# Block matching, gated DCT filtering, normalisation and a 5x5 convolution per image

A Trainium2 kernel in Tile, and a series of changes to it. Each change is traced through the code, then its result is given.

For each image the kernel normalises `x`, scores 25 window offsets per pixel, keeps the eight best, gathers those pixels by one-hot matmuls, runs three pointwise and depthwise layers, multiplies by a DCT, projects back, normalises again and applies a banded 5x5 convolution. The step loop makes passes `i` = 3, 2, 1, 0; the search for the next image is cut into generator tasks in queues `D`, `A` and `P`, advanced in each pass by `tick`, `run("A")` and `run("P")`. `manual_schedule(engines=ORDERED)` keeps PE, DVE and ACT in code order, and Tile grants slots and semaphores. In `depthwise_t` row group `r` writes bank `e = (r - dy + 1) % 4`, so two tap groups put different row tiles into one bank; each later group waits, through `add_manual_dep`, on an ACT copy of a matmul that follows the earlier group. The Trainium skill's page "TensorE: Matmul & The Clock Gate" states that matmuls complete in program order, so that copy shows the earlier group has finished.

## The inputs

The reference program's inputs, by name, type and shape:

~~~text
x: float32 [8, 32, 128, 128]
L0_conv_dct_w: float32 [256, 8, 1, 1]
L0_conv_w1: float32 [256, 256, 1, 1]
L0_conv_w2: float32 [256, 1, 3, 3]
L0_conv_w3: float32 [256, 256, 1, 1]
L0_conv_w4: float32 [256, 1, 3, 3]
L0_conv_w5: float32 [256, 256, 1, 1]
L0_conv_w6: float32 [256, 1, 3, 3]
L0_conv_inv_dct_w: float32 [256, 8, 1, 1]
L0_conv_agg_w: float32 [32, 256, 1, 1]
L1_conv_kernel: float32 [5, 5]
~~~

## The kernel

This version passes the check below.

~~~python
from collections import deque
from contextlib import ExitStack
import concourse.bass as bass
import concourse.tile as tile
from concourse import mybir
from concourse._compat import with_exitstack
SYNC = mybir.DependencyInfo(mybir.DependencyClass.Sync, mybir.DependencyReason.DATA)
F32 = mybir.dt.float32
BF16 = mybir.dt.bfloat16
U32 = mybir.dt.uint32
AF = mybir.ActivationFunctionType
ALU = mybir.AluOpType
ORDERED = {mybir.EngineType.PE, mybir.EngineType.DVE, mybir.EngineType.Activation}
P = 128
C, K, H, W = 32, 8, 128, 128
CK = C * K
NO = 25
R = 8
NS = H // R
TW = 12
NT = 11
QW = TW + 4
HR = 38
HX = W + 4
EPS = 1e-5
C_ID = 2
C_B = 132
C_G = C_B + 152
C_G2 = C_G + 128
C_M32 = C_G2 + 32
C_M16 = C_M32 + 32
C_Q = C_M16 + 16
C_BASE = C_Q + 1
C_N = C_BASE + 4
@with_exitstack
def bm3d_conv_preact(
    ctx: ExitStack,
    tc: tile.TileContext,
    x: bass.AP,
    dct_w: bass.AP,
    w1: bass.AP,
    w2: bass.AP,
    w3: bass.AP,
    w4: bass.AP,
    w5: bass.AP,
    w6: bass.AP,
    inv_w: bass.AP,
    agg_w: bass.AP,
    k5: bass.AP,
    consts: bass.AP,
    out: bass.AP,
):
    nc = tc.nc
    NB = x.shape[0]
    const = ctx.enter_context(tc.tile_pool(name="const", bufs=1))
    cst = const.tile([P, C_N], F32, name="cst")
    nc.sync.dma_start(cst, consts)
    ident = cst[:, C_ID : C_ID + P]
    lw1 = const.tile([P, 2, CK], F32, name="lw1")
    lw3 = const.tile([P, 2, CK], F32, name="lw3")
    lw5 = const.tile([P, 2, CK], F32, name="lw5")
    ldct = const.tile([P, 2, P], F32, name="ldct")
    lagg = const.tile([P, 2, C], F32, name="lagg")
    dwd = const.tile([P, 3, 3, 4, 3, C], F32, name="dwd")
    tb = [const.tile([P, 4, 3, W], F32, name=f"t{i}") for i in range(3)]
    tv = [const.tile([P, R + 2, W + 2], F32, name=f"tv{i}") for i in range(3)]
    for t in tv:
        nc.gpsimd.memset(t, 0.0)
    dwv = const.tile([P, 3, 9], F32, name="dwv")
    for n, w in enumerate((w2, w4, w6)):
        nc.sync.dma_start(dwv[:, n], w[P:CK].rearrange("p o a b -> p (o a b)"))
    band = const.tile([P, 5, P], F32, name="band")
    ones = const.tile([C, P], F32, name="ones")
    nc.gpsimd.memset(ones, 1.0)
    neg = const.tile([P, 60], F32, name="neg")
    nc.vector.memset(neg, 0.0)
    nc.vector.tensor_copy(neg[:, 28:32], cst[:, C_B + 24 : C_B + 24 + P : 32])
    nplace = const.tile([P, 1], F32, name="nplace")
    nc.vector.tensor_scalar(nplace, cst[:, C_Q : C_Q + 1], -1.0, None, op0=ALU.mult)
    fenced = const.tile([P, 1], F32, name="fenced")
    inner = const.tile([P, 2], F32, name="inner")
    for i in range(2):
        nc.vector.tensor_reduce(
            inner[:, i : i + 1],
            cst[:, C_M32 + 3 * i : C_M32 + C : 4],
            axis=mybir.AxisListType.X,
            op=ALU.add,
        )
    nc.vector.tensor_scalar(inner, inner, -1.0, 1.0, op0=ALU.mult, op1=ALU.add)
    with tc.tile_pool(name="setup", bufs=1) as sp, tc.tile_pool(
        name="setup_ps", bufs=2, space=bass.MemoryType.PSUM
    ) as spp:
        dwt = sp.tile([P, 3, 4, 9], F32, name="dwt")
        for n, w in enumerate((w2, w4, w6)):
            for g in range(4):
                nc.sync.dma_start(
                    dwt[C * g : C * (g + 1), n],
                    w[:P].rearrange("(q c) o a b -> c q (o a b)", c=C),
                )
            for dy in range(3):
                nc.vector.tensor_tensor(
                    dwd[:, n, dy],
                    cst[:, C_M32 : C_M32 + C]
                    .unsqueeze(1)
                    .unsqueeze(1)
                    .to_broadcast([P, 4, 3, C]),
                    dwt[:, n, :, 3 * dy : 3 * dy + 3].unsqueeze(3).to_broadcast([P, 4, 3, C]),
                    ALU.mult,
                )
        wide = {}
        for name, w in (("w1", w1), ("w3", w3), ("w5", w5)):
            t = sp.tile([P, 2, CK], F32, name=f"nat_{name}", tag=f"nat_{name}")
            nc.sync.dma_start(t, w.rearrange("(m p) i a b -> p m (i a b)", p=P))
            if name == "w1":
                nat, t = t, sp.tile([P, 2, CK], F32, name="w1_kc")
                for m in range(2):
                    nc.vector.tensor_copy(
                        t[:, m].rearrange("p (k c) -> p k c", c=C),
                        nat[:, m].rearrange("p (c k) -> p k c", k=K),
                    )
            wide[name] = t
        for name, dst in (("w1", lw1), ("w3", lw3), ("w5", lw5)):
            for g in range(2):
                ps = spp.tile([P, CK], F32, name=f"ps_{name}_{g}", tag="ps")
                for m in range(2):
                    src = wide[name][:, m, g * P : (g + 1) * P]
                    nc.tensor.transpose(ps[:, m * P : (m + 1) * P], src, ident)
                nc.scalar.copy(dst[:, g], ps)
        dq = sp.tile([P, 2, K], F32, name="dq")
        for k in range(K):
            for m in range(2):
                nc.sync.dma_start(
                    dq[16 * k : 16 * (k + 1), m],
                    dct_w.rearrange("(m c i) k a b -> k m c (i a b)", m=2, i=K)[k, m],
                )
        m16 = sp.tile([P, 16], F32, name="m16")
        nc.vector.tensor_add(
            m16, cst[:, C_M32 : C_M32 + 16], cst[:, C_M32 + 16 : C_M32 + C]
        )
        for m in range(2):
            nc.vector.tensor_tensor(
                ldct[:, m].rearrange("p (c i) -> p c i", i=K),
                m16.unsqueeze(2).to_broadcast([P, 16, K]),
                dq[:, m].unsqueeze(1).to_broadcast([P, 16, K]),
                ALU.mult,
            )
        iv = sp.tile([P, 2, K], F32, name="iv")
        nc.sync.dma_start(iv, inv_w.rearrange("(m p) k a b -> p m (k a b)", p=P))
        ag = sp.tile([C, CK], F32, name="ag")
        nc.sync.dma_start(ag, agg_w.rearrange("c i a b -> c (i a b)"))
        for m in range(2):
            ib = sp.tile([P, P], F32, name=f"ib_{m}", tag="ib")
            nc.vector.tensor_tensor(
                ib.rearrange("p (c k) -> p c k", k=K),
                cst[:, C_M16 : C_M16 + 16].unsqueeze(2).to_broadcast([P, 16, K]),
                iv[:, m].unsqueeze(1).to_broadcast([P, 16, K]),
                ALU.mult,
            )
            ps = spp.tile([P, C], F32, name=f"ps_ag_{m}", tag="ps")
            nc.tensor.transpose(ps, ag[:, m * P : (m + 1) * P], ident[:C, :C])
            agt = sp.tile([P, C], F32, name=f"agt_{m}", tag="agt")
            nc.scalar.copy(agt, ps)
            ps2 = spp.tile([P, C], F32, name=f"ps_ia_{m}", tag="ps")
            nc.tensor.matmul(ps2, ib, agt, start=True, stop=True)
            nc.scalar.copy(lagg[:, m], ps2)
        kb = sp.tile([P, 25], F32, name="kb")
        nc.sync.dma_start(kb, k5.rearrange("a b -> (a b)").partition_broadcast(P))
        for dx in range(5):
            nc.vector.tensor_scalar(
                band[:, dx], cst[:, 0:P], kb[:, dx : dx + 1], None, op0=ALU.mult
            )
            for i in range(1, 5):
                nc.vector.scalar_tensor_tensor(
                    band[:, dx],
                    cst[:, i : i + P],
                    kb[:, 5 * i + dx : 5 * i + dx + 1],
                    band[:, dx],
                    op0=ALU.mult,
                    op1=ALU.add,
                )
    keep = ctx.enter_context(tc.tile_pool(name="keep", bufs=1))
    xnp = ctx.enter_context(tc.tile_pool(name="xn", bufs=1))
    xbp = ctx.enter_context(tc.tile_pool(name="xb", bufs=2))
    accp = ctx.enter_context(tc.tile_pool(name="acc", bufs=1))
    work = ctx.enter_context(tc.tile_pool(name="work", bufs=2))
    dram = ctx.enter_context(
        tc.tile_pool(name="dram", bufs=2, space=bass.MemoryType.DRAM)
    )
    ps_dw = ctx.enter_context(
        tc.tile_pool(name="ps_dw", bufs=1, space=bass.MemoryType.PSUM)
    )
    ps_x = ctx.enter_context(
        tc.tile_pool(name="ps_x", bufs=3, space=bass.MemoryType.PSUM)
    )
    ps_d = ctx.enter_context(
        tc.tile_pool(name="ps_d", bufs=1, space=bass.MemoryType.PSUM)
    )
    dsum = keep.tile([P, R + 2, W + 2], F32, name="dsum")
    nc.gpsimd.memset(dsum, 0.0)
    xtd, xbd, idxd, x1d, stats = {}, {}, {}, {}, {}
    queues = {"D": deque(), "A": deque(), "P": deque()}
    PAIR = 1.7
    pairs = [0]
    def push(task):
        want = next(task, None)
        if want:
            queues[want[0]].append((want[1], task))
    def run(which, credit=1e9):
        q, took = queues[which], 0.0
        for _ in range(len(q) if which != "D" else 1000):
            i = next((i for i, (c, _) in enumerate(q) if c != PAIR or pairs[0] < 2), None)
            if i is None or took >= credit:
                break
            cost, task = q[i]
            del q[i]
            took += cost
            pairs[0] += cost == PAIR
            push(task)
        if which == "P":
            pairs[0] = 0
        return took
    def inverse_std(dst, var, tmp):
        nc.vector.tensor_scalar(tmp, var, EPS, None, op0=ALU.add)
        yield "A", 0
        nc.scalar.activation(tmp, tmp, AF.Sqrt)
        yield "D", 0.1
        nc.vector.reciprocal(dst, tmp)
    def group_stats(mv, name):
        lhsT = cst[:, C_G : C_G + P]
        mr = work.tile([P, 2], F32, name=f"mr_{name}", tag="mr")
        tmp = work.tile([P, 2], F32, name=f"tmp_{name}", tag="stmp")
        yield "P", 0
        pm = ps_x.tile([P, 512], F32, name=f"pm_{name}", tag="x")
        nc.tensor.matmul(pm[:, 0:1], lhsT, mv[:, 0:1], start=True, stop=True)
        nc.scalar.copy(mr[:, 0:1], pm[:, 0:1])
        yield "D", 0.3
        nc.vector.tensor_sub(tmp[:, 0:1], mv[:, 0:1], mr[:, 0:1])
        nc.vector.scalar_tensor_tensor(
            tmp[:, 1:2], tmp[:, 0:1], tmp[:, 0:1], mv[:, 1:2], op0=ALU.mult, op1=ALU.add
        )
        yield "P", 0
        pv = ps_x.tile([P, 512], F32, name=f"pv_{name}", tag="x")
        nc.tensor.matmul(pv[:, 0:1], lhsT, tmp[:, 1:2], start=True, stop=True)
        nc.scalar.copy(tmp[:, 0:1], pv[:, 0:1])
        yield "D", 0.2
        yield from inverse_std(mr[:, 1:2], tmp[:, 0:1], tmp[:, 0:1])
        return mr
    def prep(b):
        xn = xnp.tile([P, HR, HX], F32, name=f"xn_{b}", tag="xn")
        for rg in range(4):
            s = slice(C * rg, C * (rg + 1))
            lo = 32 * rg - 3
            a, z = max(lo, 0), min(lo + HR, H)
            nc.sync.dma_start(xn[s, a - lo : z - lo, 2 : 2 + W], x[b, :, a:z, :])
            for r in range(HR):
                y = lo + r
                if y < 0 or y >= H:
                    y = min(max(y, 0), H - 1)
                    nc.sync.dma_start(
                        xn[s, r : r + 1, 2 : 2 + W], x[b, :, y : y + 1, :]
                    )
        yield "P", 0
        yield "D", 5.5
        st = work.tile([P, 8, 6], F32, name=f"st_{b}", tag="st")
        for i in range(8):
            nc.vector.bn_stats(
                st[:, i], xn[:, 3 + 4 * i : 7 + 4 * i, 2 : 2 + W]
            )
        mv = work.tile([P, 2], F32, name=f"mv_{b}", tag="mv")
        nc.vector.bn_aggr(mv, st.rearrange("p a b -> p (a b)"))
        yield "A", 0
        nc.scalar.copy(xn[:, :, 0:2], xn[:, :, 2:3].to_broadcast([P, HR, 2]))
        nc.scalar.copy(
            xn[:, :, 2 + W :], xn[:, :, 1 + W : 2 + W].to_broadcast([P, HR, 2])
        )
        mr = yield from group_stats(mv, f"a{b}")
        nc.vector.tensor_scalar(
            xn, xn, mr[:, 0:1], mr[:, 1:2], op0=ALU.subtract, op1=ALU.mult
        )
        push(sources(b, xn))
        idx = work.tile([P, 4, 8, K, 4], U32, name=f"idx_{b}", tag="idx", bufs=1)
        left = [32]
        for i in range(5):
            nr = 8 if i < 4 else 2
            wc = W // 2 if i < 4 else W
            halves = [W // wc]
            for x0 in range(0, W, wc):
                pd = ps_d.tile([P, 512], F32, name=f"pd_{b}_{i}_{x0}", tag="pd")
                seen = set()
                for o2 in range(13, NO, 2):
                    yield "D", PAIR
                    push(
                        squares(b, i, pd, seen, xn, o2, 8 * i + 2, nr, x0, wc, halves, idx, left)
                    )
    def sources(b, xn):
        xl = dram.tile([H, W, C], F32, name=f"xl_{b}", tag="xl")
        for r in range(0, 32, 4):
            yield "P", 0
            pt = ps_x.tile([P, 4, P], F32, name=f"px_{b}_{r}", tag="x")
            for q in range(4):
                nc.tensor.transpose(pt[:, q], xn[:, 3 + r + q, 2 : 2 + W], ident)
            xs = work.tile([P, 4, P], F32, name=f"xs_{b}_{r}", tag="xs")
            nc.scalar.copy(xs, pt)
            for q in range(4):
                nc.gpsimd.dma_start(
                    xl.rearrange("(g r) x c -> r x g c", g=4)[r + q],
                    xs[:, q].rearrange("p (g c) -> p g c", c=C),
                )
        xt = xtd[b] = dram.tile([H, QW, NT, C], F32, name=f"xtd_{b}", tag="xtd")
        for j in range(QW):
            ta, tz = (1 if j < 2 else 0), (NT if j < 10 else NT - 1)
            xa = TW * ta + j - 2
            nc.gpsimd.dma_start(
                xt[:, j, ta:tz], xl[:, xa : xa + TW * (tz - ta - 1) + 1 : TW]
            )
        for ja, jz, t, at in ((0, 2, 0, 0), (10, QW, NT - 1, W - 1)):
            nc.gpsimd.dma_start(
                xt[:, ja:jz, t], xl[:, at : at + 1].to_broadcast([H, jz - ja, C])
            )
    def squares(b, i, pd, seen, xn, o2, a, nr, x0, wc, halves, idx, left):
        ds = []
        for e in range(2):
            o = o2 + e
            dy, dx = o // 5 - 2, o % 5 - 2
            cs, n = x0 - max(dx, 0) + 2, wc + abs(dx)
            df = work.tile([P, R + 2, 66], F32, name=f"df_{b}_{i}_{x0}_{o}", tag="df", bufs=4)
            if n * (nr + dy) > (R + 2) * 66:
                raise ValueError("df")
            d = df.rearrange("p r c -> p (r c)")[:, : (nr + dy) * n].rearrange(
                "p (r c) -> p r c", c=n
            )
            nc.vector.tensor_sub(
                d,
                xn[:, a - dy : a + nr, cs : cs + n],
                xn[:, a : a + nr + dy, cs + dx : cs + dx + n],
            )
            k = (o2 - 13) // 2
            ds.append((2 if e == 0 else 0, k + e, dy, max(dx, 0), d))
            ds.append((1 if e else 3, 5 - k, 0, max(-dx, 0), d))
        yield "A", 0
        nc.scalar.activation(ds[0][4], ds[0][4], AF.Square)
        nc.scalar.activation(ds[2][4], ds[2][4], AF.Square)
        yield "P", 0
        for j, at, r0, c0, d in ds:
            nc.tensor.matmul(
                pd[C * j : C * (j + 1), : nr * wc],
                neg[:, 28 - 4 * at : 60 - 4 * at],
                d[:, r0 : r0 + nr, c0 : c0 + wc],
                start=j not in seen,
                stop=o2 == 23,
                skip_group_check=True,
            )
            seen.add(j)
        if o2 < 23:
            return
        if i and x0 == 0:
            nc.scalar.copy(dsum[:, 0:2, 1 : 1 + W], dsum[:, 8:10, 1 : 1 + W])
        if i == 0:
            cuts = [(0, 1, inner[:, 0:1]), (1, nr, 1.0)]
        elif i == 4:
            cuts = [(0, 1, 1.0), (1, 2, inner[:, 1:2])]
        else:
            cuts = [(0, nr, 1.0)]
        for u, v, scale in cuts:
            nc.scalar.activation(
                dsum[:, 2 + u : 2 + v, 1 + x0 : 1 + x0 + wc],
                pd[:, u * wc : v * wc].rearrange("p (r w) -> p r w", w=wc),
                AF.Copy,
                scale=scale,
            )
        halves[0] -= 1
        if halves[0]:
            return
        yield "D", 4.6
        j0 = 2 if i == 0 else 0
        nj = (2 if i == 4 else 8) - j0
        v = work.tile([P, R, W + 2], F32, name=f"v_{b}_{i}", tag="v", bufs=1)
        cost = work.tile([P, R, W], F32, name=f"cost_{b}_{i}", tag="cost", bufs=1)
        nc.vector.tensor_add(
            v[:, :nj], dsum[:, j0 : j0 + nj], dsum[:, j0 + 1 : j0 + 1 + nj]
        )
        nc.vector.tensor_add(v[:, :nj], v[:, :nj], dsum[:, j0 + 2 : j0 + 2 + nj])
        nc.vector.tensor_add(cost[:, :nj], v[:, :nj, 0:W], v[:, :nj, 1 : 1 + W])
        nc.vector.tensor_add(cost[:, :nj], cost[:, :nj], v[:, :nj, 2 : 2 + W])
        for h in range(0, nj, 4):
            yield "P", 0
            hr = min(4, nj - h)
            pt = ps_x.tile([P, 4, P], F32, name=f"pt_{b}_{i}_{h}", tag="x")
            for q in range(hr):
                nc.tensor.transpose(pt[:, q], cost[:, h + q], ident)
            ct = work.tile([P, 4, P], F32, name=f"ct_{b}_{i}_{h}", tag="ct")
            for j, (o, n) in enumerate(((12, 7), (0, 6), (13, 6), (1, 6))):
                nc.scalar.copy(
                    ct[:, :hr, 4 * o : 4 * o + 8 * n - 4]
                    if n == 1
                    else ct[:, :hr].rearrange("p h (z r) -> p h z r", r=4)[:, :, o : o + 2 * n - 1 : 2],
                    pt[:, :hr, C * j : C * j + 4 * n].rearrange("p h (a r) -> p h a r", r=4),
                )
            mx = work.tile([P, 16, K], F32, name=f"mx_{b}_{i}_{h}", tag="mx")
            for q in range(hr):
                yield "D", 1.85
                y = 8 * i - 2 + j0 + h + q
                for rg in range(4):
                    c25 = ct[:, q, rg : rg + 4 * NO - 3 : 4]
                    nc.vector.max(mx[:, 4 * q + rg], c25)
                    nc.vector.max_index(
                        idx[:, rg, y // 4, :, y % 4], mx[:, 4 * q + rg], c25
                    )
                left[0] -= 1
                if not left[0]:
                    push(places(b, idx))
    def places(b, idx):
        dst = idxd[b] = dram.tile([32, K * 4, W], BF16, name=f"idxd_{b}", tag="idxd")
        for rg in range(4):
            yield "D", 2.6
            o = work.tile([P, 256], F32, name=f"o_{b}_{rg}", tag="lin_o", bufs=1)
            ct = work.tile([P, 256], F32, name=f"cn_{b}_{rg}", tag="lin_c", bufs=1)
            nc.vector.tensor_copy(o, idx[:, rg].rearrange("p s k y -> p (s k y)"))
            nc.vector.tensor_scalar(ct, o, 5.0, None, op0=ALU.is_ge)
            for lim in (10.0, 15.0, 20.0):
                nc.vector.scalar_tensor_tensor(
                    ct, o, lim, ct, op0=ALU.is_ge, op1=ALU.add
                )
            nc.vector.scalar_tensor_tensor(
                o, ct, float(QW - 5), o, op0=ALU.mult, op1=ALU.add
            )
            o3 = o.rearrange("p (s y) -> p s y", y=4)
            nc.vector.tensor_tensor(
                o3,
                o3,
                cst[:, C_BASE : C_BASE + 4].unsqueeze(1).to_broadcast([P, 64, 4]),
                ALU.add,
            )
            yield "P", 0
            for h in range(2):
                pt = ps_x.tile([P, 512], F32, name=f"pi_{b}_{rg}_{h}", tag="x")
                nc.tensor.transpose(pt[:, :P], o[:, h * P : (h + 1) * P], ident)
                li = work.tile([P, P], BF16, name=f"li_{b}_{rg}_{h}", tag="li")
                nc.scalar.copy(li, pt[:, :P])
                s = 8 * rg + 4 * h
                nc.gpsimd.dma_start(
                    dst[s : s + 4].rearrange("s k x -> (s k) x"), li
                )
        ready.add(b)
    ready = set()
    xbs, xts, ibs, selss = {}, {}, {}, {}
    def gather_load(b, s4, g):
        if g == 0:
            xt = xts[b, s4] = work.tile([P, NT, C], F32, name=f"xt_{b}_{s4}", tag="xt")
            ys = [min(max(4 * s4 - 2 + r, 0), H - 1) for r in range(8)]
            if ys[7] - ys[0] == 7:
                nc.sync.dma_start(
                    xt.rearrange("p t c -> p (t c)"),
                    xtd[b][ys[0] : ys[0] + 8].rearrange("r x t c -> (r x) (t c)"),
                )
            else:
                for r, y in enumerate(ys):
                    nc.sync.dma_start(
                        xt[QW * r : QW * (r + 1)].rearrange("p t c -> p (t c)"),
                        xtd[b][y].rearrange("x t c -> x (t c)"),
                    )
        for k2 in range(2):
            ib = work.tile(
                [P, 2, 4, W], BF16, name=f"ib_{b}_{s4}_{g}_{k2}", tag="ib", bufs=4
            )
            k0 = 4 * g + 2 * k2
            nc.sync.dma_start(
                ib.rearrange("p k y x -> p (k y x)"),
                idxd[b][s4, 4 * k0 : 4 * k0 + 8]
                .rearrange("k x -> (k x)")
                .partition_broadcast(P),
            )
            ibs[b, s4, g, k2] = ib
    def gather_select(b, s4, g):
        for k2 in range(2):
            sel = work.tile(
                [P, 2, 4, W], F32, name=f"sel_{b}_{s4}_{g}_{k2}", tag="sel", bufs=4
            )
            ib = ibs.pop((b, s4, g, k2))
            if k2:
                nc.scalar.activation(ib, ib, AF.Square, bias=nplace)
                nc.scalar.activation(sel, ib, AF.Relu, scale=-1.0, bias=1.0)
            else:
                nc.vector.tensor_scalar(
                    sel, ib, cst[:, C_Q : C_Q + 1], None, op0=ALU.is_equal
                )
            selss[b, s4, g, k2] = sel
    def gather_pixels(b, s4, g):
        n, h = s4 // 2, s4 % 2
        if h == 0 and g == 0:
            xbs[b, n] = xbp.tile([P, 2, R, W], F32, name=f"xb_{b}_{n}", tag="xb")
        xb, xt = xbs[b, n], xts[b, s4]
        sels = [selss.pop((b, s4, g, k2)) for k2 in range(2)]
        pg = ps_x.tile([P, 4, W], F32, name=f"pg_{b}_{s4}_{g}", tag="x")
        for t in range(NT):
            xa, xz = TW * t, min(TW * (t + 1), W)
            for j in range(4):
                nc.tensor.matmul(
                    pg[C * j : C * (j + 1), :, xa:xz],
                    xt[:, t],
                    sels[j // 2][:, j % 2, :, xa:xz],
                    start=True,
                    stop=True,
                )
        since.append(nc.scalar.copy(xb[:, g, 4 * h : 4 * h + 4], pg))
        if h == 1 and g == 1:
            nc.sync.dma_start(xbd[b][:, :, R * n : R * (n + 1)], xb)
    def rows_before_t(i, b, n):
        t = tb[i - 1]
        if n < NS:
            nc.sync.dma_start(t[64:P, :, 0], t[64:P, :, 2])
        else:
            nc.gpsimd.memset(t[64:P, :, 0], 0.0)
    def rows_before_v(i, b, n):
        v = tv[i - 1]
        if n < NS:
            nc.sync.dma_start(v[:, 0:2], v[:, R : R + 2])
        else:
            nc.gpsimd.memset(v[:, 0 : i + 1], 0.0)
    def pointwise_v(i, b, n, lhsT, src):
        v = tv[i - 1]
        if n == NS:
            nc.gpsimd.memset(v[:, i + 1 : 6], 0.0)
        r0, r1 = (i - 1 if n == 0 else 0), (R if n < NS else i - 1)
        for h in range(0, r1, 4):
            hr = min(4, r1 - h)
            ps = ps_x.tile([P, 4, W], F32, name=f"pv{i}_{b}_{n}_{h}", tag="x")
            for g in range(2):
                nc.tensor.matmul(
                    ps[:, :hr],
                    lhsT[:, g, P:CK],
                    src(g)[:, h : h + hr],
                    start=g == 0,
                    stop=g == 1,
                )
            a = max(h, r0)
            since.append(nc.scalar.copy(v[:, 2 + a : 2 + h + hr, 1 : 1 + W], ps[:, a - h : hr]))
    def pointwise_t(i, b, n, lhsT, src):
        t = tb[i - 1]
        nb = 2 if n < NS else 1
        if n == NS and i == 1:
            nc.gpsimd.memset(t[:, :, 1], 0.0)
            return
        for q in range(2):
            if q:
                yield 1
            ps = ps_x.tile([P, 2, 2, W], F32, name=f"p{i}_{b}_{n}_{q}", tag="x")
            for e in range(2):
                s = slice(C * (2 * q + e), C * (2 * q + e + 1))
                for g in range(2):
                    rows = src(g)
                    for r in range(4):
                        nc.tensor.matmul(
                            ps[C * r : C * (r + 1), e, :nb],
                            lhsT[:, g, s],
                            rows[:, r : r + 4 * nb - 3 : 4],
                            start=g == 0,
                            stop=g == 1,
                        )
            since.append(nc.scalar.copy(t[:, 2 * q : 2 * q + 2, 1 : 1 + nb], ps[:, :, :nb]))
        yield 1
        if n == 0:
            for r in range(i - 1):
                nc.gpsimd.memset(t[C * r : C * (r + 1), :, 1], 0.0)
        elif n == NS:
            for r in range(i - 1, 4):
                nc.gpsimd.memset(t[C * r : C * (r + 1), :, 1], 0.0)
    def depthwise_v(i, b, n):
        v = tv[i - 1]
        nr = R if n < NS else 4
        out_ = accp.tile([P, R, W], F32, name=f"acc{i}_{b}_{n}_1", tag=f"acc{i}1")
        acc = out_[:, :nr]
        for k, (dy, dx) in enumerate(
            ((1, 1), (0, 0), (0, 1), (0, 2), (1, 0), (1, 2), (2, 0), (2, 1), (2, 2))
        ):
            tap = dwv[:, i - 1, 3 * dy + dx : 3 * dy + dx + 1]
            rows = v[:, dy : dy + nr, dx : dx + W]
            if k == 0:
                nc.scalar.activation(acc, rows, AF.Copy, scale=tap)
                yield out_
            else:
                nc.vector.scalar_tensor_tensor(
                    acc, rows, tap, acc, op0=ALU.mult, op1=ALU.add
                )
        yield
        nc.scalar.activation(acc, acc, funcs[i - 1])
        rows_before_v(i, b, n)
    def depthwise_t(i, b, n):
        t = tb[i - 1]
        nb = 2 if n < NS else 1
        pt = ps_dw.tile([P, 4, 512], F32, name=f"pw{i}_{b}_{n}", tag="dw")
        for dy in (0, 1, -1):
            after = (since or [fence()])[0] if dy else None
            for dx in (0, -1, 1):
                xa, xz = max(0, -dx), min(W, W - dx)
                for r in range(4):
                    e = (r - dy + 1) % 4
                    blk = (e > 0) + (e - 1 + dy - r + 4 * (e == 0)) // 4
                    for j in range(4):
                        to = pt[C * j : C * (j + 1), e, : nb * W]
                        mm = nc.tensor.matmul(
                            to.rearrange("p (k w) -> p k w", w=W)[:, :, xa:xz],
                            dwd[C * r : C * (r + 1), i - 1, dy + 1, j, dx + 1],
                            t[C * r : C * (r + 1), j, blk : blk + nb, xa + dx : xz + dx],
                            start=dy == 0 and dx == 0,
                            stop=True,
                            skip_group_check=True,
                        )
                        if after:
                            tc.add_manual_dep(mm.ins, after.ins.name, SYNC)
                            after = None
            since.clear()
            yield 1
        acc = accp.tile([P, R, W], F32, name=f"acc{i}_{b}_{n}_0", tag=f"acc{i}0")
        nc.scalar.activation(
            acc.rearrange("p (k e) w -> p e k w", e=4)[:, :, :nb],
            pt[:, :, : nb * W].rearrange("p e (k w) -> p e k w", w=W),
            funcs[i - 1],
        )
        rows_before_t(i, b, n)
        accs[i, b, n][0] = acc
    def final_load(b, n):
        j0, j1 = (3, R) if n == 0 else (0, R if n < NS else 3)
        ya, yz = R * n - 3 + j0, R * n - 3 + j1
        whole = j1 - j0 == R
        nr, nw = (2, W) if whole else (j1 - j0, C)
        xr = work.tile([P, 2 * W], F32, name=f"xr_{b}_{n}", tag="xr")
        xr = xr[:, : nr * nw].rearrange("p (r w) -> p r w", w=nw)
        for j in range(4):
            ra = ya + 2 * j if whole else ya
            xa = 0 if whole else C * j
            nc.sync.dma_start(
                xr[C * j : C * (j + 1)], x[b, :, ra : ra + nr, xa : xa + nw]
            )
        xf = xbp.tile([P, 2, R, W], F32, name=f"xf_{b}_{n}", tag="xf", bufs=1)
        src = xbd[b].rearrange("(j m c) g y x -> g m j c y x", j=4, m=2)
        for g in range(2):
            for m in range(2):
                nc.sync.dma_start(
                    xf[64 * g : 64 * (g + 1), m, j0:j1], src[g, m, :, :, ya:yz]
                )
        return xr, xf, j0, j1
    def final_dct(b, n, acc, xf, j0, j1):
        for r0 in range(0, R, 4):
            a, z = max(r0, j0), min(r0 + 4, j1)
            if a >= z:
                continue
            for m in range(2):
                ps = ps_x.tile([P, 4, W], F32, name=f"pc_{b}_{n}_{m}_{r0}", tag="x")
                nc.tensor.matmul(
                    ps[:, : z - a], ldct[:, m], xf[:, m, a:z], start=True, stop=True
                )
                nc.vector.tensor_mul(acc[m][:, a:z], acc[m][:, a:z], ps[:, : z - a])
                yield 1
    def final_add(b, n, acc, xr, j0, j1):
        ya = R * n - 3 + j0
        whole = j1 - j0 == R
        nr, nw = (2, W) if whole else (j1 - j0, C)
        pa = ps_x.tile([P, 512], F32, name=f"pa_{b}_{n}", tag="x")
        pa = pa[:, : nr * nw].rearrange("p (r w) -> p r w", w=nw)
        for m in range(2):
            for j in range(4):
                ra = 2 * j if whole else j0
                xa = 0 if whole else C * j
                nc.tensor.matmul(
                    pa[C * j : C * (j + 1)],
                    lagg[:, m],
                    acc[m][:, ra : ra + nr, xa : xa + nw],
                    start=m == 0,
                    stop=m == 1,
                )
        nc.vector.tensor_add(xr, xr, pa)
        nc.vector.bn_stats(stats[b][:, n], xr)
        for j in range(4):
            ra = ya + 2 * j if whole else ya
            xa = 0 if whole else C * j
            nc.gpsimd.dma_start(
                x1d[b][:, ra : ra + nr, xa : xa + nw], xr[C * j : C * (j + 1)]
            )
    def layer1(b):
        yield "D", 0.2
        mv = work.tile([P, 2], F32, name=f"mv1_{b}", tag="mv1")
        nc.vector.bn_aggr(mv, stats[b].rearrange("p a b -> p (a b)"))
        mr = yield from group_stats(mv, f"b{b}")
        dg = work.tile([C, 2, C], F32, name=f"dg_{b}", tag="dg")
        for i in range(2):
            nc.vector.tensor_scalar(
                dg[:, i], ident[:C, :C], mr[:C, i : i + 1], None, op0=ALU.mult
            )
        yield "P", 0
        pb = ps_x.tile([P, 512], F32, name=f"pb_{b}", tag="x")
        nc.tensor.matmul(
            pb[:, : 2 * C], ones, dg.rearrange("p a b -> p (a b)"), start=True, stop=True
        )
        bc = work.tile([P, 2, C], F32, name=f"bc_{b}", tag="bc")
        nc.scalar.copy(bc.rearrange("p a b -> p (a b)"), pb[:, : 2 * C])
        xys = {}
        def load(c):
            if c < C:
                xys[c] = work.tile([P, 4, W], F32, name=f"xy_{b}_{c}", tag="xy")
                nc.sync.dma_start(xys[c], x1d[b][c : c + 4].rearrange("c y x -> y c x"))
        load(0)
        for c in range(0, C, 4):
            yield "D", 1.4
            xy = xys.pop(c)
            xm = work.tile([P, 4, W], F32, name=f"xm_{b}_{c}", tag="xm", bufs=1)
            for i in range(4):
                nc.vector.tensor_scalar(
                    xm[:, i],
                    xy[:, i],
                    bc[:, 0, c + i : c + i + 1],
                    bc[:, 1, c + i : c + i + 1],
                    op0=ALU.subtract,
                    op1=ALU.mult,
                )
            load(c + 4)
            yield "P", 0
            ps = ps_x.tile([P, 4, W], F32, name=f"p5_{b}_{c}", tag="x")
            for n, dx in enumerate((0, -2, -1, 1, 2)):
                xa, xz = max(0, -dx), min(W, W - dx)
                nc.tensor.matmul(
                    ps[:, :, xa:xz],
                    band[:, dx + 2],
                    xm[:, :, xa + dx : xz + dx],
                    start=n == 0,
                    stop=n == 4,
                )
            yield "D", 0.7
            nc.vector.tensor_add(xy, xy, ps)
            nc.gpsimd.dma_start(out[b, c : c + 4].rearrange("c y x -> y c x"), xy)
        done.add(b)
    done = set()
    steps = [(b, n) for b in range(NB) for n in range(NS + 1)]
    units = [
        (b, 2 * n + h, g) if n < NS else None
        for b, n in steps
        for h in range(2)
        for g in range(2)
    ]
    lws, funcs = (lw1, lw3, lw5), (AF.Relu, AF.Relu, AF.Sigmoid)
    accs, fins = {}, {}
    def unit(stage, u):
        if 0 <= u < len(units) and units[u]:
            stage(*units[u])
    def source(i, b, n):
        src = xbs.pop((b, n), None) if i == 1 else accs.pop((i - 1, b, n))
        return (lambda g: src[:, g]) if i == 1 else (lambda g: src[g])
    total = 5.5 + 3.3 + 54 * 1.7 + 5 * 4.6 + 32 * 1.85 + 4 * 2.6 + 8 * 2.1
    owed = [0.0]
    def tick(i):
        owed[0] += total / (NS - 2) * (0.4 if i == 0 else 0.2)
        owed[0] -= run("D", owed[0]) if owed[0] > 0 else 0
        owed[0] = min(owed[0], 6.0)
    def until(cond, credit):
        while not cond():
            run("D", credit)
            run("A")
            run("P")
    since = []
    def fence():
        ps = ps_x.tile([P, 512], F32, name=nc.get_next_instruction_name(), tag="x")
        nc.tensor.matmul(ps[:, 0:1], ident, ident[:, 0:1], start=True, stop=True)
        return nc.scalar.copy(fenced, ps[:, 0:1])
    with tc.manual_schedule(engines=ORDERED):
        push(prep(0))
        until(lambda: 0 in ready, 4.0)
        xbd[0] = dram.tile([P, 2, H, W], F32, name="xbd_0", tag="xbd")
        for i in range(3):
            nc.gpsimd.memset(tb[i][64:P, :, 0], 0.0)
        for u in range(6):
            unit(gather_load, u)
            unit(gather_select, u - 1)
            unit(gather_pixels, u - 2)
        u = 4
        dt = dv = iter(())
        for s in range(len(steps) + 2):
            if s < len(steps):
                b, n = steps[s]
                if n == 0 and b + 1 < NB:
                    push(prep(b + 1))
                if n == NS - 1 and b + 1 < NB:
                    until(lambda: b + 1 in ready, 4.0)
                    xbd[b + 1] = dram.tile([P, 2, H, W], F32, name=f"xbd_{b+1}", tag="xbd")
            for i in (3, 2, 1, 0):
                si = s - (i - 1 if i else 2)
                live = 0 <= si < len(steps)
                parts = iter(())
                new_v = iter(())
                if live:
                    bi, ni = steps[si]
                next(dt, None)
                if live and i:
                    src = source(i, bi, ni)
                    pointwise_v(i, bi, ni, lws[i - 1], src)
                    new_v = depthwise_v(i, bi, ni)
                    accs[i, bi, ni] = [None, next(new_v)]
                    parts = pointwise_t(i, bi, ni, lws[i - 1], src)
                elif live:
                    if ni == 0:
                        x1d[bi] = dram.tile([C, H, W], F32, name=f"x1d_{bi}", tag="x1d")
                        stats[bi] = work.tile([P, NS + 1, 6], F32, name=f"stat_{bi}", tag="stat")
                    xr, xf, j0, j1 = fins.pop(si)
                    parts = final_dct(bi, ni, accs[3, bi, ni], xf, j0, j1)
                if s < len(steps):
                    unit(gather_select, u + 1)
                    unit(gather_load, u + 2)
                    tick(i)
                next(new_v, None)
                if not i:
                    if s < len(steps):
                        unit(gather_pixels, u)
                        u += 1
                    for _ in range(2):
                        next(parts, None)
                if next(dt, None) and not i:
                    since.append(fence())
                for _ in parts:
                    pass
                next(dt, None)
                if i and s < len(steps):
                    unit(gather_pixels, u)
                    u += 1
                run("A")
                next(dv, None)
                next(dt, None)
                dv = new_v
                dt = depthwise_t(i, bi, ni) if live and i else iter(())
                run("P")
                if live and not i:
                    final_add(bi, ni, accs.pop((3, bi, ni)), xr, j0, j1)
                    if ni == NS:
                        push(layer1(bi))
                if not i and 0 <= s - 1 < len(steps):
                    fins[s - 1] = final_load(*steps[s - 1])
        until(lambda: NB - 1 in done, 4.0)
_INS = [
    "x",
    "L0_conv_dct_w",
    "L0_conv_w1",
    "L0_conv_w2",
    "L0_conv_w3",
    "L0_conv_w4",
    "L0_conv_w5",
    "L0_conv_w6",
    "L0_conv_inv_dct_w",
    "L0_conv_agg_w",
    "L1_conv_kernel",
]
def _constants():
    import numpy as np
    c = np.zeros((P, C_N), np.float32)
    p = np.arange(P)
    c[p, C_ID + p] = 1.0
    c[p, C_B + 32 * (p // 32) + 24] = -1.0
    pair = (p % 32) // 2
    c[:, C_G : C_G + P] = (pair[:, None] == pair[None, :]) / 8.0
    c[:C, C_G2 : C_G2 + C] = (pair[:C, None] == pair[None, :C]) / 2.0
    c[p, C_M32 + p % 32] = 1.0
    c[p, C_M16 + p // 8] = 1.0
    c[:, C_Q] = p
    c[:, C_BASE : C_BASE + 4] = (p % TW)[:, None] + QW * np.arange(4)[None, :]
    return c
def kernel(**inputs):
    import numpy as _np
    import concourse.bacc as _bacc
    import concourse.tile as _tile
    from concourse import mybir as _mybir
    from concourse.bass_utils import run_bass_kernel_spmd as _run
    nc = _bacc.Bacc("TRN2", target_bir_lowering=False, num_devices=1)
    arrays, args = {}, []
    given = {name: inputs[name] for name in _INS}
    given["consts"] = _constants()
    for name, a in given.items():
        a = _np.ascontiguousarray(a)
        arrays[f"in_{name}_dram"] = a
        args.append(
            nc.dram_tensor(
                f"in_{name}_dram", a.shape, _mybir.dt.from_np(a.dtype), kind="ExternalInput"
            ).ap()
        )
    shape = given["x"].shape
    args.append(
        nc.dram_tensor("out_0_dram", shape, _mybir.dt.float32, kind="ExternalOutput").ap()
    )
    with _tile.TileContext(nc) as tc:
        bm3d_conv_preact(tc, *args)
    r = _run(nc, [arrays], core_ids=[0])
    return r.results[0]["out_0_dram"]
~~~

## The check

Each version is built for the chip and then run in the instruction-level simulator with its race detector on. The run must end, and the outputs must be finite and agree with the reference within bounds. A version can fail by a data race (a PSUM bank conflict among them), a semaphore race, a deadlock, NaN or inf, wrong values, a read of memory that it has not written, or a refusal by the build. The simulator fills memory that was never written with NaN and refuses most reads of bytes that still belong to an earlier tile. Tile gives a tile its slot at its first write; tiles of one tag take their slots in the order in which the code first writes them, while other ready work may be reordered; a deadlock over slots is found when the kernel is built.

## Change 1, to the kernel above

~~~diff
--- before.py
+++ after.py
@@ -557,7 +557,7 @@
                             start=g == 0,
                             stop=g == 1,
                         )
-            since.append(nc.scalar.copy(t[:, 2 * q : 2 * q + 2, 1 : 1 + nb], ps[:, :, :nb]))
+            nc.scalar.copy(t[:, 2 * q : 2 * q + 2, 1 : 1 + nb], ps[:, :, :nb])
         yield 1
         if n == 0:
             for r in range(i - 1):
@@ -588,35 +588,41 @@
     def depthwise_t(i, b, n):
         t = tb[i - 1]
         nb = 2 if n < NS else 1
-        pt = ps_dw.tile([P, 4, 512], F32, name=f"pw{i}_{b}_{n}", tag="dw")
-        for dy in (0, 1, -1):
-            after = (since or [fence()])[0] if dy else None
+        pt = [
+            ps_dw.tile([P, 2, 2, W], F32, name=f"pw{i}_{b}_{n}_{e}", tag=f"dw{e}")
+            for e in range(2)
+        ]
+        taps = dwd[:, i - 1]
+        for parts in (
+            [(0, 1, 0, 96, taps[:, 0], 1)],
+            [(1, 1, 0, P, taps[:, 1], 1)],
+            [(0, 0, 0, 64, taps[:, 2], 1), (1, 0, 64, P, taps[:, 2], 0)],
+            [(0, 0, 96, P, taps[:, 0], 0), (1, 0, 0, C, None, 1)],
+        ):
             for dx in (0, -1, 1):
                 xa, xz = max(0, -dx), min(W, W - dx)
-                for r in range(4):
-                    e = (r - dy + 1) % 4
-                    blk = (e > 0) + (e - 1 + dy - r + 4 * (e == 0)) // 4
-                    for j in range(4):
-                        to = pt[C * j : C * (j + 1), e, : nb * W]
-                        mm = nc.tensor.matmul(
-                            to.rearrange("p (k w) -> p k w", w=W)[:, :, xa:xz],
-                            dwd[C * r : C * (r + 1), i - 1, dy + 1, j, dx + 1],
-                            t[C * r : C * (r + 1), j, blk : blk + nb, xa + dx : xz + dx],
-                            start=dy == 0 and dx == 0,
+                for j in range(4):
+                    for e, h, lo, hi, w_, blk in parts:
+                        if w_ is None:
+                            lhsT = t[lo:hi, j, 0, C * (dx + 1) : C * (dx + 2)]
+                        else:
+                            lhsT = w_[lo:hi, j, dx + 1]
+                        nc.tensor.matmul(
+                            pt[e][C * j : C * (j + 1), h, :nb, xa:xz],
+                            lhsT,
+                            t[lo:hi, j, blk : blk + nb, xa + dx : xz + dx],
+                            start=h == 1 and dx == 0,
                             stop=True,
                             skip_group_check=True,
                         )
-                        if after:
-                            tc.add_manual_dep(mm.ins, after.ins.name, SYNC)
-                            after = None
-            since.clear()
-            yield 1
+        yield
+        yield
+        yield
         acc = accp.tile([P, R, W], F32, name=f"acc{i}_{b}_{n}_0", tag=f"acc{i}0")
-        nc.scalar.activation(
-            acc.rearrange("p (k e) w -> p e k w", e=4)[:, :, :nb],
-            pt[:, :, : nb * W].rearrange("p e (k w) -> p e k w", w=W),
-            funcs[i - 1],
-        )
+        rows = acc.rearrange("p (k e) w -> p e k w", e=4)
+        for e in range(2):
+            o = rows[:, 1:3, :nb] if e == 0 else rows[:, 0:4:3, :nb]
+            nc.scalar.activation(o, pt[e][:, :, :nb], funcs[i - 1])
         rows_before_t(i, b, n)
         accs[i, b, n][0] = acc
     def final_load(b, n):
@@ -748,7 +754,7 @@
     total = 5.5 + 3.3 + 54 * 1.7 + 5 * 4.6 + 32 * 1.85 + 4 * 2.6 + 8 * 2.1
     owed = [0.0]
     def tick(i):
-        owed[0] += total / (NS - 2) * (0.4 if i == 0 else 0.2)
+        owed[0] += total / (NS - 0.6) * (0.4 if i == 0 else 0.2)
         owed[0] -= run("D", owed[0]) if owed[0] > 0 else 0
         owed[0] = min(owed[0], 6.0)
     def until(cond, credit):
~~~

The change rewrites `depthwise_t` to sum several 32-partition row groups of `t` per matmul into two one-bank `pt` tiles, without fences, and slows `tick`. Two things are to be checked: whether each row group of `taps` holds the kernel row that its output row needs, and whether `t[lo:hi, j, 0, ...]`, read as `lhsT` where `w_` is `None`, holds written tap weights.

Setup fills `dwt[C * g : C * (g + 1), n]` from the same `w[:P]` for all four `g`, and `dwd[:, n, dy]` is that tile times a diagonal mask. `taps[:, 0]` therefore holds kernel row 0 in every 32-partition group. The entry `(0, 1, 0, 96, taps[:, 0], 1)` contracts row groups 0, 1 and 2 into output row 2, which needs kernel rows 0, 1 and 2 in turn. That sum is wrong.

`t` is `tb[i - 1]`, shape `[P, 4, 3, W]`, and no line clears it whole. Block 0 is written only on `[64:P, :, 0]`, by the memset before the loop and by `rows_before_t`; `pointwise_t` writes blocks 1 and 2. Partitions 0 to 63 of block 0 are never written.

The entry `(1, 0, 0, C, None, 1)` takes `t[lo:hi, j, 0, ...]` on partitions 0 to 31 as weights, already in the first call, `depthwise_t(1, 0, 0)`. The wrong sums would show only when outputs are compared after the run, so this read is met first. A chip would multiply by leftover bytes.

Verdict: it reads memory that it has not written, or goes out of bounds.

Result: the version read memory that it had not written, or went out of bounds.

~~~text
RuntimeError: Attempt to read data for sbuf tensor t0_66 (id: 13) accessed memory that's uninitialized
~~~

## Change 2, to the kernel above

~~~diff
--- before.py
+++ after.py
@@ -199,8 +199,6 @@
     nc.gpsimd.memset(dsum, 0.0)
     xtd, xbd, idxd, x1d, stats = {}, {}, {}, {}, {}
     queues = {"D": deque(), "A": deque(), "P": deque()}
-    PAIR = 1.7
-    pairs = [0]
     def push(task):
         want = next(task, None)
         if want:
@@ -208,16 +206,11 @@
     def run(which, credit=1e9):
         q, took = queues[which], 0.0
         for _ in range(len(q) if which != "D" else 1000):
-            i = next((i for i, (c, _) in enumerate(q) if c != PAIR or pairs[0] < 2), None)
-            if i is None or took >= credit:
+            if not q or took >= credit:
                 break
-            cost, task = q[i]
-            del q[i]
+            cost, task = q.popleft()
             took += cost
-            pairs[0] += cost == PAIR
             push(task)
-        if which == "P":
-            pairs[0] = 0
         return took
     def inverse_std(dst, var, tmp):
         nc.vector.tensor_scalar(tmp, var, EPS, None, op0=ALU.add)
@@ -288,7 +281,7 @@
                 pd = ps_d.tile([P, 512], F32, name=f"pd_{b}_{i}_{x0}", tag="pd")
                 seen = set()
                 for o2 in range(13, NO, 2):
-                    yield "D", PAIR
+                    yield "D", 1.7
                     push(
                         squares(b, i, pd, seen, xn, o2, 8 * i + 2, nr, x0, wc, halves, idx, left)
                     )
@@ -748,7 +741,7 @@
     total = 5.5 + 3.3 + 54 * 1.7 + 5 * 4.6 + 32 * 1.85 + 4 * 2.6 + 8 * 2.1
     owed = [0.0]
     def tick(i):
-        owed[0] += total / (NS - 2) * (0.4 if i == 0 else 0.2)
+        owed[0] += total / (NS - 0.6) * (0.4 if i == 0 else 0.2)
         owed[0] -= run("D", owed[0]) if owed[0] > 0 else 0
         owed[0] = min(owed[0], 6.0)
     def until(cond, credit):
~~~

The change removes the `PAIR` limit from `run`, so queued tasks are taken strictly in order, and lowers the rate in `tick`. Two things are to be checked: whether the `squares` matmuls that free the four `df` slots can issue without later DVE work, and whether the `ps_x` slots used by `final_dct` are freed by `tensor_mul` before those matmuls need the PE.

`df` has `bufs=4`, and each `squares` pair writes two tiles, freed by matmuls that `run("P")` issues at the end of the pass. `total` is 210, so an `i == 0` tick adds 210 / 15.4 * 0.4 = 5.45. Following `owed` through the queue, the `i == 0` tick of `s == 28`, during image 2's search, has credit 3.90 and only `prep` queued. Since 1.7 and 3.4 lie below 3.90, it takes three pairs: six tiles for four slots.

`ps_x` has three slots. `final_dct` handles a whole step in that pass and needs four tiles, each freed by its `tensor_mul`, issued on the DVE after the tick.

PE, DVE and ACT keep code order. The DVE stops at the third pair's first `tensor_sub`, which needs the first pair's matmuls. On the PE those stand behind the fourth `final_dct` matmul. That matmul waits for one of three slots held by the first three tiles, and their `tensor_mul`s stand behind the stopped `tensor_sub`. The circle is closed.

Verdict: it deadlocks.

Result: the version deadlocked.

~~~text
DeadlockException: Deadlock detected!
Tile xn_3_32890 (needed by I-32891, InstDMACopy from kernel.py::247) is waiting for a slot of tag 'xn' of pool 'xn' (bufs=1); all of that tag's slots are held by xn_2_16878.
Tile xf_1_10_28488 (needed by I-28489, InstDMACopy from kernel.py::632) is waiting for a slot of tag 'xf' of pool 'xb' (bufs=1); all of that tag's slots are held by xf_1_9_27531.
Tile xr_1_11_29425 (needed by I-29426, InstDMACopy from kernel.py::625) is waiting for a slot of tag 'xr' of pool 'work' (bufs=2); all of that tag's slots are held by xr_1_10_28483, xr_1_9_27526.
Tile df_2_4_0_15_28281 (needed by I-28282, InstTensorTensor from kernel.py::325) is waiting for a slot of tag 'df' of pool 'work' (bufs=4); all of that tag's slots are held by df_2_3_64_23_28272, df_2_3_64_24_28274, df_2_4_0_13_28277, df_2_4_0_14_28279.
[cut]
~~~

## Change 3, to the kernel above

~~~diff
--- before.py
+++ after.py
@@ -748,7 +748,7 @@
     total = 5.5 + 3.3 + 54 * 1.7 + 5 * 4.6 + 32 * 1.85 + 4 * 2.6 + 8 * 2.1
     owed = [0.0]
     def tick(i):
-        owed[0] += total / (NS - 2) * (0.4 if i == 0 else 0.2)
+        owed[0] += total / (NS - 0.6) * (0.4 if i == 0 else 0.2)
         owed[0] -= run("D", owed[0]) if owed[0] > 0 else 0
         owed[0] = min(owed[0], 6.0)
     def until(cond, credit):
~~~

The change divides `total` by `NS - 0.6` instead of `NS - 2` in `tick`, so less queued DVE work is issued per step. Two things are to be checked: whether `until` finishes what remains of `prep(b + 1)` before `gather_load` uses `xtd[b + 1]` and `idxd[b + 1]`, and whether tiles kept live longer by delayed tasks still fit their slots.

Step `s` loads up to unit 4s + 9, and unit 4s + 8 opens step `s + 2`. Image `b + 1` opens two steps after `n == NS - 1`, and `until(lambda: b + 1 in ready, 4.0)` stands at the top of that step. `ready.add(b)` follows the last `idxd` DMA of `places`. `sources` needs eight `run("P")` calls, while 54 pairs at two per call need 27, so `xtd[b + 1]` exists too. The first place holds.

Whatever the credit, `pairs[0] < 2` admits two pairs between `run("P")` calls. They fill the four `df` slots, and the next pair waits on matmuls issued in an earlier pass, ahead of `final_dct` on the PE.

`cost` has one slot, freed by a strip's last transposes. Following `owed` at 13.64 per step, one loop tick takes a new strip's `4.6` task ahead of them: `s == 12`, `i == 3`. No PE or ACT instruction before that pass's `run("P")` waits on a later DVE one, so the transposes issue and the slot returns.

Verdict: it passes the check.

Result: the version passed the check.

## Change 4, on top of change 3

~~~diff
--- before.py
+++ after.py
@@ -288,7 +288,7 @@
                 pd = ps_d.tile([P, 512], F32, name=f"pd_{b}_{i}_{x0}", tag="pd")
                 seen = set()
                 for o2 in range(13, NO, 2):
-                    yield "D", PAIR
+                    yield "D", 1.7
                     push(
                         squares(b, i, pd, seen, xn, o2, 8 * i + 2, nr, x0, wc, halves, idx, left)
                     )
@@ -476,14 +476,9 @@
             sel = work.tile(
                 [P, 2, 4, W], F32, name=f"sel_{b}_{s4}_{g}_{k2}", tag="sel", bufs=4
             )
-            ib = ibs.pop((b, s4, g, k2))
-            if k2:
-                nc.scalar.activation(ib, ib, AF.Square, bias=nplace)
-                nc.scalar.activation(sel, ib, AF.Relu, scale=-1.0, bias=1.0)
-            else:
-                nc.vector.tensor_scalar(
-                    sel, ib, cst[:, C_Q : C_Q + 1], None, op0=ALU.is_equal
-                )
+            nc.vector.tensor_scalar(
+                sel, ibs.pop((b, s4, g, k2)), cst[:, C_Q : C_Q + 1], None, op0=ALU.is_equal
+            )
             selss[b, s4, g, k2] = sel
     def gather_pixels(b, s4, g):
         n, h = s4 // 2, s4 % 2
~~~

The change writes the literal `1.7` where `prep` yielded `PAIR`, and has `gather_select` build every `sel` with a DVE `is_equal`. Two things are to be checked: whether `run` still holds back a third pair before the four `df` slots are freed, and whether the DVE's in-order writes of `sel` wait only for `gather_pixels` matmuls already issued.

`PAIR = 1.7` still stands beside `pairs`, and `prep` now yields the same float literal. `c != PAIR` and `cost == PAIR` compare values, and no other task yields 1.7: the rest are 0, 0.1, 0.2, 0.3, 0.7, 1.4, 1.85, 2.6, 4.6 and 5.5. `run` still stops at two pairs until `run("P")` clears `pairs[0]`. Two pairs fill the four `df` slots, and the next pair waits only on matmuls already issued.

`sel` has `bufs=4` and a unit writes two. Each pass calls `unit(gather_select, u + 1)` before `unit(gather_pixels, u)`, so units `u` and `u + 1` hold all four. The slots being reused belong to unit `u - 1`, whose `gather_pixels` matmuls were issued in the previous pass. The six-turn loop before the steps keeps the same distance.

The values agree. Indices in `ib` reach at most 4 * 16 + 4 + 11 + 48 = 127, exact in BF16, so `is_equal` gives one on the matching partition and zero elsewhere, which is what `Relu` of one minus the squared difference gave.

Verdict: it passes the check.

Result: the version passed the check.

## Change 5, to the kernel above

~~~diff
--- before.py
+++ after.py
@@ -788,7 +788,6 @@
                 new_v = iter(())
                 if live:
                     bi, ni = steps[si]
-                next(dt, None)
                 if live and i:
                     src = source(i, bi, ni)
                     pointwise_v(i, bi, ni, lws[i - 1], src)
@@ -806,18 +805,11 @@
                     unit(gather_load, u + 2)
                     tick(i)
                 next(new_v, None)
-                if not i:
-                    if s < len(steps):
-                        unit(gather_pixels, u)
-                        u += 1
-                    for _ in range(2):
-                        next(parts, None)
-                if next(dt, None) and not i:
-                    since.append(fence())
                 for _ in parts:
                     pass
-                next(dt, None)
-                if i and s < len(steps):
+                for _ in range(3):
+                    next(dt, None)
+                if s < len(steps):
                     unit(gather_pixels, u)
                     u += 1
                 run("A")
~~~

The change issues the three tap groups of `depthwise_t` back to back after `parts`, puts `gather_pixels` behind them in every stage, and drops the extra `fence`. Two things are to be checked: whether each later tap group waits on a copy whose matmul follows the preceding group, and whether each `fence` gets a `ps_x` slot and reaches its ACT copy without awaiting later work.

A tap group is 48 matmuls, then `since.clear()` and `yield 1`. The new loop resumes `dt` at once, with nothing issued between, so `since` is empty when `dy` is 1 and again when it is -1. `(since or [fence()])[0]` then calls `fence()`, whose matmul stands directly behind the finished group on the PE. The Trainium skill's page "TensorE: Matmul & The Clock Gate" states that matmuls complete in program order, so the awaited copy proves the preceding group done. The first place holds.

`ps_x` has three slots, and `parts` is exhausted before the first `next(dt, None)`. In passes 2 and 1 the pass's own tiles are freed by ACT copies already issued, and a `p5` tile of `layer1` that waits for its `tensor_add` holds one slot of the three. In pass 0 up to four `final_dct` tiles are freed by `tensor_mul`s already issued, behind at most two pairs whose `df` slots return through matmuls of earlier `run("P")` calls. The order of the queued DVE tasks is that of the kernel above.

On ACT, `gather_select` ahead of the fence copy needs `sel` slots read by the previous pass's `gather_pixels`. The moved `gather_pixels` reads `sel` tiles written a pass earlier. No circle forms.

Verdict: it passes the check.

Result: the version passed the check.

## Change 6, to the kernel above

~~~diff
--- before.py
+++ after.py
@@ -534,7 +534,7 @@
                     stop=g == 1,
                 )
             a = max(h, r0)
-            since.append(nc.scalar.copy(v[:, 2 + a : 2 + h + hr, 1 : 1 + W], ps[:, a - h : hr]))
+            nc.scalar.copy(v[:, 2 + a : 2 + h + hr, 1 : 1 + W], ps[:, a - h : hr])
     def pointwise_t(i, b, n, lhsT, src):
         t = tb[i - 1]
         nb = 2 if n < NS else 1
@@ -557,7 +557,7 @@
                             start=g == 0,
                             stop=g == 1,
                         )
-            since.append(nc.scalar.copy(t[:, 2 * q : 2 * q + 2, 1 : 1 + nb], ps[:, :, :nb]))
+            nc.scalar.copy(t[:, 2 * q : 2 * q + 2, 1 : 1 + nb], ps[:, :, :nb])
         yield 1
         if n == 0:
             for r in range(i - 1):
~~~

The change stops `pointwise_v` and `pointwise_t` from appending their copies to `since`, leaving `gather_pixels` and `fence` to supply what `depthwise_t` waits on. Two things are to be checked: whether the added `fence` calls obtain `ps_x` slots and ACT turns without a cycle, and whether `since[0]` always names a copy whose matmul follows the previous tap group.

In passes 2 and 1 `gather_pixels` comes after the third tap group, so `since` is empty for `dy` 1 and -1 and each calls `fence()`. Ahead of the first stand up to two `pointwise_v` tiles, ahead of the second also up to two `pointwise_t` tiles. Each is freed by an ACT copy issued right after its matmuls, so a slot of the three always returns. On ACT the fence copy follows `gather_select`, whose `sel` slots were read by matmuls of the previous pass, and the first tap of `depthwise_v`, whose old `acc` readers are already issued. In pass 0 `gather_pixels` returns its slot through its ACT copy, and the two `final_dct` tiles return theirs through `tensor_mul`s already issued.

`since.clear()` ends every group, and both remaining sources issue matmul and copy in one call. Any entry found later therefore has its matmul behind the preceding group.

In pass 0 that entry is the `gather_pixels` copy for `dy` 1, or a new fence when there is no unit to gather. For `dy` -1 it is the one from `since.append(fence())`. PE matmuls complete in order, so both waits cover the group.

Verdict: it passes the check.

Result: the version passed the check.

## Change 7, on top of change 4

~~~diff
--- before.py
+++ after.py
@@ -288,7 +288,7 @@
                 pd = ps_d.tile([P, 512], F32, name=f"pd_{b}_{i}_{x0}", tag="pd")
                 seen = set()
                 for o2 in range(13, NO, 2):
-                    yield "D", 1.7
+                    yield "D", PAIR
                     push(
                         squares(b, i, pd, seen, xn, o2, 8 * i + 2, nr, x0, wc, halves, idx, left)
                     )
@@ -497,7 +497,7 @@
                     start=True,
                     stop=True,
                 )
-        since.append(nc.scalar.copy(xb[:, g, 4 * h : 4 * h + 4], pg))
+        nc.scalar.copy(xb[:, g, 4 * h : 4 * h + 4], pg)
         if h == 1 and g == 1:
             nc.sync.dma_start(xbd[b][:, :, R * n : R * (n + 1)], xb)
     def rows_before_t(i, b, n):
@@ -743,7 +743,7 @@
     total = 5.5 + 3.3 + 54 * 1.7 + 5 * 4.6 + 32 * 1.85 + 4 * 2.6 + 8 * 2.1
     owed = [0.0]
     def tick(i):
-        owed[0] += total / (NS - 0.6) * (0.4 if i == 0 else 0.2)
+        owed[0] += total / (NS - 2) * (0.4 if i == 0 else 0.2)
         owed[0] -= run("D", owed[0]) if owed[0] > 0 else 0
         owed[0] = min(owed[0], 6.0)
     def until(cond, credit):
~~~

The change restores `PAIR` in `prep` and `NS - 2` in `tick`, and stops `gather_pixels` from appending its copy to `since`. Two things are to be checked: whether `depthwise_t` in the `i == 0` pass still waits on a copy issued after its preceding tap group, and whether the `fence` made there can take a `ps_x` slot between `final_dct` tiles without a cycle.

In pass 0 the first `next(dt, None)` issues the `dy` 0 group and ends with `since.clear()`. `gather_pixels` and two `final_dct` turns follow, and none of them appends. `(since or [fence()])[0]` therefore makes a fence, its matmul behind the `dy` 0 group. After the `dy` 1 group the driver runs `since.append(fence())`, and the last group waits on that copy. PE matmuls complete in program order, so each wait covers the group before it. Passes 2 and 1 take `pointwise_v` and `pointwise_t` copies, or a fence where those issue none.

At the first fence the last `ps_x` tiles written are `pg` and two `final_dct` tiles. `pg` is freed by its ACT copy, issued ahead of the fence copy, and its `sel` inputs were written a pass earlier. The fence takes that slot, or, while a `p5` tile of `layer1` holds one, a slot that a `tensor_mul` already issued returns, and its own ACT copy returns it.

The later `final_dct` tiles need at most the first two `tensor_mul`s. Those follow a tick that `pairs[0] < 2` limits to two pairs, whose four `df` slots return through matmuls of earlier passes. Nothing awaited stands behind its waiter.

Verdict: it passes the check.

Result: the version passed the check.

## Change 8, on top of change 3

~~~diff
--- before.py
+++ after.py
@@ -502,7 +502,7 @@
                     start=True,
                     stop=True,
                 )
-        since.append(nc.scalar.copy(xb[:, g, 4 * h : 4 * h + 4], pg))
+        nc.scalar.copy(xb[:, g, 4 * h : 4 * h + 4], pg)
         if h == 1 and g == 1:
             nc.sync.dma_start(xbd[b][:, :, R * n : R * (n + 1)], xb)
     def rows_before_t(i, b, n):
@@ -534,7 +534,7 @@
                     stop=g == 1,
                 )
             a = max(h, r0)
-            since.append(nc.scalar.copy(v[:, 2 + a : 2 + h + hr, 1 : 1 + W], ps[:, a - h : hr]))
+            nc.scalar.copy(v[:, 2 + a : 2 + h + hr, 1 : 1 + W], ps[:, a - h : hr])
     def pointwise_t(i, b, n, lhsT, src):
         t = tb[i - 1]
         nb = 2 if n < NS else 1
~~~

The change stops `gather_pixels` and `pointwise_v` from appending to `since`, so only `pointwise_t` and `fence` feed it. Two things are to be checked: whether the `pointwise_t` copy in `since[0]` comes from a matmul issued after the preceding `depthwise_t` tap group, and whether the `fence` used when `since` is empty waits only on `ps_x` and ACT work issued earlier.

In passes 2 and 1 the order is the `dy` 0 group, `pointwise_v`, the `dy` 1 group, `parts`, the `dy` -1 group. `since.clear()` ends each group, so for `dy` -1 the list holds only copies that `pointwise_t` appended during `parts`. Their matmuls were issued in the same generator turn, after the `dy` 1 group. The Trainium skill's page "TensorE: Matmul & The Clock Gate" has matmuls complete in program order, so `since[0]` covers that group. When `pointwise_t` returns early, at `n == NS` and `i == 1`, the list is empty and a fence is made there.

For `dy` 1 the list is always empty, so `fence()` issues its matmul behind the `dy` 0 group. In passes 2 and 1 the `ps_x` tiles ahead of it are up to two from `pointwise_v`, freed by ACT copies that precede the fence copy.

In pass 0 they are `pg`, freed by its ACT copy, and two `final_dct` tiles, freed by `tensor_mul`s already issued. The second fence there can reuse the first one's slot. Every wait points at earlier code.

Verdict: it passes the check.

Result: the version passed the check.
